# A change to a kernel

A Trainium2 kernel in raw Bass. Each change is traced through the code before it is run; then its result is given, and at the end why.

## The inputs

From the reference program:

~~~python
kernel_name = 'mk_xattn_ffn_d2_seqx_r8_cf6c20'
~~~

The reference program's inputs, by name, type and shape:

~~~text
x: float32 [2, 512, 128]
ctx_1024: float32 [2, 77, 128]
L0_xattn_Wqkv: float32 [384, 128]
L0_xattn_Wout: float32 [128, 128]
L0_xattn_b_out: float32 [128]
L0_xattn_Wgate: float32 [128, 128]
L0_xattn_b_gate: float32 [128]
L0_xattn_gamma: float32 [128]
L0_xattn_beta: float32 [128]
L0_ffn_Wg: float32 [128, 8]
L0_ffn_bg: float32 [8]
L0_ffn_W1: float32 [8, 128, 512]
L0_ffn_b1: float32 [8, 512]
L0_ffn_W2: float32 [8, 512, 128]
L0_ffn_b2: float32 [8, 128]
L1_xattn_W_Q: float32 [128, 128]
L1_xattn_b_Q: float32 [128]
L1_xattn_W_K: float32 [128, 128]
L1_xattn_b_K: float32 [128]
L1_xattn_W_V: float32 [128, 128]
L1_xattn_b_V: float32 [128]
L1_xattn_W_O: float32 [128, 128]
L1_xattn_b_O: float32 [128]
L1_ffn_router_w: float32 [8, 128]
L1_ffn_w1: float32 [8, 128, 512]
L1_ffn_w2: float32 [8, 512, 128]
~~~

## The kernel

This version passes the check below.

~~~python
import numpy as np
import concourse.bass as bass
from concourse import mybir
from contextlib import ExitStack
B, T, D = 2, 512, 128
KV = 77
H, DH = 16, 8
P = 128
TILES = B * T // P
TB = T // P
HALF = H // 2
UNITS = 2 * TILES
UB = 2 * TB
HB = HALF // 2
PAIR = 2 * P
E, K2 = 8, 2
FF = 512
FC = FF // P
SLOT = 384
SC = SLOT // P
NSLOT = E * SLOT
CAP_D = int(1.25 * B * T * K2 / E) + 1
EPS = 1e-5
SCALE = DH ** -0.5
GATE_DIV = float(np.float32(1.0) / np.float32(1.0 + 1e-6))
C_COS, C_SIN, C_BIAS, C_MASK, C_IOTA = 0, T, 2 * T, 2 * T + TB * KV, 2 * T + TB * KV + H
C_END = C_IOTA + E
R_BOUT, R_BGATE, R_BO, R_BV, R_BG, R_B2 = 0, D, 2 * D, 3 * D, 4 * D, 4 * D + E
R_END = R_B2 + E * D
V_GAMMA, V_BETA, V_BOUT, V_BQ, V_BK, V_B1 = 0, 1, 2, 3, 4, 5
V_END = V_B1 + E * FC
W_NAMES = ["q0", "q0p", "k0", "k0p", "v0", "out0", "gate0", "q1", "k1", "v1", "o1"]
def resized_bias():
    n = 128
    pos = np.arange(n, dtype=np.float64)
    dist = np.abs(pos[None, :] - pos[:, None])
    bias = np.exp(-dist * 0.1) - dist * 0.05
    def weights(out):
        inv = n / out
        at = (np.arange(out) + 0.5) * inv - 0.5
        w = np.maximum(0.0, 1.0 - np.abs(at[None, :] - np.arange(n)[:, None]) / max(inv, 1.0))
        return w / w.sum(axis=0, keepdims=True)
    return (weights(T).T @ bias @ weights(KV)).astype(np.float32)
def constants():
    c = np.zeros((P, C_END), np.float32)
    half = DH // 2
    inv_freq = 1.0 / 10000.0 ** (np.arange(0, DH, 2, dtype=np.float32) / np.float32(DH))
    freqs = np.arange(T, dtype=np.float32)[:, None] * inv_freq.astype(np.float32)[None, :]
    lane = np.arange(P) % DH
    angle = freqs[:, lane % half].T.astype(np.float32)
    c[:, C_COS:C_COS + T] = np.cos(angle.astype(np.float64))
    c[:, C_SIN:C_SIN + T] = np.where(lane[:, None] < half, -1.0, 1.0) * np.sin(angle.astype(np.float64))
    bias = resized_bias().reshape(TB, P, KV)
    c[:, C_BIAS:C_BIAS + TB * KV] = bias.transpose(1, 0, 2).reshape(P, TB * KV)
    c[:, C_MASK:C_MASK + H] = SCALE * (np.arange(P)[:, None] // DH == np.arange(H)[None, :])
    c[:, C_IOTA:C_IOTA + E] = np.arange(E)[None, :]
    return c
def two_block_kernel(nc, x, ctx, consts, sq, cols, rows, wg, wr, w1b, w2b, w1d, w2d, out):
    F32, BF16, U32 = mybir.dt.float32, mybir.dt.bfloat16, mybir.dt.uint32
    ALU = mybir.AluOpType
    ACT = mybir.ActivationFunctionType
    AX = mybir.AxisListType
    with ExitStack() as stack:
        def sb(name, shape, dt=F32):
            return stack.enter_context(nc.sbuf_tensor(name, shape, dt))
        def sem(name):
            return stack.enter_context(nc.semaphore(name))
        sent = [nc.dram_tensor(f"sent{m}", (NSLOT, D), F32, kind="Internal").ap() for m in range(2)]
        back = [nc.dram_tensor(f"back{m}", (NSLOT + 1, D), F32, kind="Internal").ap() for m in range(2)]
        cst = sb("cst", [P, C_END])
        sqw = sb("sqw", [P, len(W_NAMES), D])
        col = sb("col", [P, V_END])
        row = sb("row", [P, R_END])
        router = sb("router", [P, 2, E])
        w1 = sb("w1", [P, E, FF])
        w2 = sb("w2", [P, E, FC, D])
        zero = sb("zero", [P, SC, D])
        ident = sb("ident", [P, P])
        tri = sb("tri", [P, P], BF16)
        ones = sb("ones", [P, P], BF16)
        power = sb("power", [P, TILES])
        xres = sb("xres", [P, TILES, D])
        hid = sb("hid", [P, TILES, D])
        base = sb("base", [P, TILES, D])
        norm = sb("norm", [P, TILES, D])
        ctxs = sb("ctxs", [KV, B, D])
        ctxn = sb("ctxn", [KV, B, D])
        stats = sb("stats", [P, TILES, 6])
        mv = sb("mv", [P, TILES, 2])
        vare = sb("vare", [P, TILES])
        rstd = sb("rstd", [P, TILES])
        inT = sb("inT", [P, B, T])
        kinT = sb("kinT", [P, B, KV])
        qT = sb("qT", [P, B, T])
        ropeb = sb("ropeb", [P, T])
        kT = sb("kT", [P, B, KV])
        ropek = sb("ropek", [P, B, KV])
        kbd = sb("kbd", [P, B, H, KV])
        vpad = sb("vpad", [KV, B, H, 32])
        onepad = sb("onepad", [KV, 4, 32])
        shifted = sb("shifted", [P, 2, 2, HB, KV])
        probs = sb("probs", [P, 2, 2, HB, KV])
        peak = sb("peak", [P, 2, 2, HB])
        probT = sb("probT", [KV, 2, H, PAIR])
        attT = sb("attT", [P, B, T])
        rden = sb("rden", [P, T])
        yT = sb("yT", [P, T])
        ytok = sb("ytok", [P, TB, D])
        ztok = sb("ztok", [P, TB, D])
        logit = sb("logit", [P, TILES, E])
        top = sb("top", [P, TILES, 8])
        topi = sb("topi", [P, TILES, 8], U32)
        topf = sb("topf", [P, TILES, K2])
        pick = sb("pick", [P, TILES, K2, E])
        picked = sb("picked", [P, TILES, E], BF16)
        ranked = sb("ranked", [P, TILES, K2, E])
        rank = sb("rank", [P, TILES, K2])
        slot = sb("slot", [P, TILES, K2])
        over = sb("over", [P, TILES, K2])
        slotu = sb("slotu", [P, TILES, K2], U32)
        wdif = sb("wdif", [P, TILES])
        wexp = sb("wexp", [P, TILES])
        wden = sb("wden", [P, TILES])
        wtok = sb("wtok", [P, TILES, K2])
        xe = sb("xe", [P, E, SC, D])
        xeT = sb("xeT", [P, 2, SLOT])
        hT = sb("hT", [P, 2, FC, SLOT])
        ye = sb("ye", [P, E, SC, D])
        got = sb("got", [P, TILES, K2, D])
        ps = stack.enter_context(nc.psum_tensor("ps", [P, 8, 512], F32))
        BT, BNUM, BDEN = 4, 6, 7
        def weight(name):
            return sqw[:, W_NAMES.index(name), :]
        s_first = sem("first_loads")
        s_rows = sem("row_loads")
        s_zeroed = sem("zeroed")
        s_w = [sem(f"expert_weights{m}") for m in range(2)]
        s_set = sem("constants_set")
        s_iset = sem("ident_steps")
        s_dve = sem("dve_order")
        s_pool = sem("pool_order")
        s_act = sem("act_order")
        s_var = sem("variances")
        s_rstd = sem("rstd_ready")
        s_ctxn = sem("ctx_normed")
        s_ctxT = sem("ctx_transposed")
        s_kin = sem("kv_input")
        s_kv = sem("kv_projected")
        s_kvsb = sem("kv_in_sbuf")
        s_kvfree = sem("kv_banks_read")
        s_norm = sem("tokens_normed")
        s_inTp = sem("tokens_transposed")
        s_inT = sem("tokens_T_in_sbuf")
        s_q = sem("q_projected")
        s_qsb = sem("q_in_sbuf")
        s_sc = [sem(f"scores{m}") for m in range(2)]
        s_scfree = [sem("scores_read0")]
        s_shift = [sem(f"shifted{m}") for m in range(2)]
        s_exp = [sem(f"probs{m}") for m in range(2)]
        s_pt = [sem(f"probs_transposed{m}") for m in range(2)]
        s_ptsb = [sem(f"probsT_in_sbuf{m}") for m in range(2)]
        s_pv = [sem(f"attended{m}") for m in range(2)]
        s_att = [sem(f"attT_ready{m}") for m in range(2)]
        s_yTp = sem("yT_projected")
        s_yT = sem("yT_in_sbuf")
        s_yz = sem("y_projected")
        s_yzfree = sem("y_read")
        s_z = sem("gate_projected")
        s_zsb = sem("gate_in_sbuf")
        s_tanh = sem("gate_tanh")
        s_base = sem("base_ready")
        s_hid = [sem(f"moe_input{m}") for m in range(2)]
        s_hTp = [sem(f"moe_input_T{m}") for m in range(2)]
        s_hTsb = [sem(f"moe_input_T_sbuf{m}") for m in range(2)]
        s_log = [sem(f"logits{m}") for m in range(2)]
        s_dif = [sem(f"weight_difference{m}") for m in range(2)]
        s_wexp = [sem(f"weight_exp{m}") for m in range(2)]
        s_pick = [sem(f"picked{m}") for m in range(2)]
        s_rank = [sem(f"ranks{m}") for m in range(2)]
        s_slot = [sem(f"slots{m}") for m in range(2)]
        s_sent = [sem(f"rows_sent{m}") for m in range(2)]
        s_xe = [sem(f"expert_rows{e}") for e in range(E)]
        s_xT = [sem(f"expert_rows_T{m}") for m in range(2)]
        s_xTsb = [sem(f"expert_rows_T_sbuf{m}") for m in range(2)]
        s_up = [sem(f"expert_up{m}") for m in range(2)]
        s_silu = [sem(f"expert_silu{m}") for m in range(2)]
        s_down = [sem(f"expert_down{m}") for m in range(2)]
        s_ye = [sem(f"expert_out{m}") for m in range(2)]
        s_back = [sem(f"rows_back{m}") for m in range(2)]
        s_got = [sem(f"rows_gathered{t}") for t in range(TILES)]
        s_sum = [sem(f"block_sum{m}") for m in range(2)]
        s_out = sem("output_written")
        FIRST = 16 * 6
        CAP = [SLOT, CAP_D]
        def tiles(b):
            return range(TB * b, TB * b + TB)
        def chunk_rows(cap, c):
            return min(P, cap - P * c)
        block = stack.enter_context(nc.Block())
        @block.sync
        def _(sp):
            sp.dma_start(ctxs[:], ctx.rearrange("b k d -> k b d")).then_inc(s_first, 16)
            sp.dma_start(cst[:], consts).then_inc(s_first, 16)
            xt = x.rearrange("b (t p) d -> p (b t) d", p=P)
            sp.dma_start(xres[:, 0:TB, :], xt[:, 0:TB, :]).then_inc(s_first, 16)
            sp.dma_start(xres[:, TB:, :], xt[:, TB:, :]).then_inc(s_first, 16)
            sp.dma_start(col[:], cols).then_inc(s_first, 16)
            sp.dma_start(sqw[:], sq.rearrange("p (n d) -> p n d", d=D)).then_inc(s_first, 16)
            sp.dma_start(row[:], rows.broadcast_to([P, R_END])).then_inc(s_rows, 16)
            sp.dma_start(router[:, 0, :], wg).then_inc(s_rows, 16)
            sp.dma_start(router[:, 1, :], wr).then_inc(s_rows, 16)
            sp.dma_start(w1[:], w1b.rearrange("p (e f) -> p e f", e=E)).then_inc(s_w[0], 16)
            sp.dma_start(w2[:], w2b.rearrange("p (e c d) -> p e c d", e=E, c=FC)).then_inc(s_w[0], 16)
            sp.wait_ge(s_set, 1)
            for m in range(2):
                for e in range(E):
                    sp.dma_start(sent[m][e * SLOT:(e + 1) * SLOT, :].rearrange("(c p) d -> p c d", p=P),
                                 zero[:]).then_inc(s_zeroed, 16)
                sp.dma_start(back[m][NSLOT:NSLOT + 1, :], zero[0:1, 0, :]).then_inc(s_zeroed, 16)
            for m in range(2):
                sp.wait_ge(s_sent[m], 16 * TILES * K2)
                for e in range(E):
                    if m == 1 and e == 0:
                        sp.wait_ge(s_xT[0], E)
                    sp.dma_start(xe[:, e, :, :], sent[m][e * SLOT:(e + 1) * SLOT, :]
                                 .rearrange("(c p) d -> p c d", p=P)).then_inc(s_xe[e], 16)
                for e in range(E):
                    sp.wait_ge(s_ye[m], e + 1)
                    sp.dma_start(back[m][e * SLOT:(e + 1) * SLOT, :].rearrange("(c p) d -> p c d", p=P),
                                 ye[:, e, :, :]).then_inc(s_back[m], 16)
                if m == 0:
                    sp.wait_ge(s_down[0], E)
                    sp.dma_start(w1[:], w1d.rearrange("p (e f) -> p e f", e=E)).then_inc(s_w[1], 16)
                    sp.dma_start(w2[:], w2d.rearrange("p (e c d) -> p e c d", e=E, c=FC)).then_inc(s_w[1], 16)
            ot = out.rearrange("b (t p) d -> p (b t) d", p=P)
            for b in range(B):
                sp.wait_ge(s_sum[1], TB * (b + 1))
                sp.dma_start(ot[:, TB * b:TB * b + TB, :], xres[:, TB * b:TB * b + TB, :]).then_inc(s_out, 16)
            sp.wait_ge(s_out, 16 * B)
        @block.gpsimd
        def _(pool):
            pool.memset(zero[:], 0.0).then_inc(s_set, 1)
            pool.memset(power[:], -0.5).then_inc(s_iset, 1)
            pool.memset(ident[:], 0.0).then_inc(s_iset, 1)
            pool.memset(tri[:], 1.0).then_inc(s_iset, 1)
            pool.memset(ones[:], 1.0).then_inc(s_iset, 1)
            pool.memset(onepad[:], 0.0).then_inc(s_iset, 1)
            pool.memset(vpad[:], 0.0).then_inc(s_iset, 1)
            pool.wait_ge(s_iset, 6)
            pool.affine_select(out=ident[:], in_=ident[:], compare_op=ALU.not_equal, fill=1.0, base=0,
                               pattern=[[-1, P]], channel_multiplier=1).then_inc(s_set, 1)
            pool.affine_select(out=tri[:], in_=tri[:], compare_op=ALU.is_gt, fill=0.0, base=0,
                               pattern=[[1, P]], channel_multiplier=-1).then_inc(s_set, 1)
            for j in range(4):
                pool.memset(onepad[:, j, DH * j:DH * j + DH], 1.0).then_inc(s_set, 1)
            step = [0]
            def deviations(n, var, parts=P):
                pool.wait_ge(s_var, n)
                pool.tensor_scalar_add(vare[0:parts, var], mv[0:parts, var, 1], EPS).then_inc(s_pool, 1)
                step[0] += 1
                pool.wait_ge(s_pool, step[0])
                pool.tensor_tensor(rstd[0:parts, var], vare[0:parts, var], power[0:parts, var],
                                   ALU.pow).then_inc(s_rstd, 1)
            def send(m, b):
                pool.wait_ge(s_slot[m], b + 1)
                if b == 0:
                    pool.wait_ge(s_zeroed, 16 * 2 * (E + 1))
                for t in tiles(b):
                    for k in range(K2):
                        pool.indirect_dma_start(
                            sent[m], bass.IndirectOffsetOnAxis(ap=slotu[:, t, k:k + 1], axis=0),
                            hid[:, t, :], None, bounds_check=NSLOT - 1, oob_is_err=False).then_inc(s_sent[m], 16)
            def fetch(m):
                pool.wait_ge(s_back[m], 16 * E)
                if m == 1:
                    pool.wait_ge(s_sum[0], TILES)
                for t in range(TILES):
                    for k in range(K2):
                        pool.indirect_dma_start(
                            got[:, t, k, :], None, back[m],
                            bass.IndirectOffsetOnAxis(ap=slotu[:, t, k:k + 1], axis=0)).then_inc(s_got[t], 16)
            groups = [0]
            def next_group():
                groups[0] += 1
                return groups[0]
            deviations(next_group(), slice(0, B), KV)
            for b in range(B):
                g = slice(TB * b, TB * b + TB)
                deviations(next_group(), g)
                pool.wait_ge(s_hid[0], b + 1)
                pool.tensor_tensor(base[:, g, :], xres[:, g, :], hid[:, g, :], ALU.add).then_inc(s_base, 1)
                deviations(next_group(), g)
            for b in range(B):
                deviations(next_group(), slice(TB * b, TB * b + TB))
                send(0, b)
            fetch(0)
            for b in range(B):
                deviations(next_group(), slice(TB * b, TB * b + TB))
            for b in range(B):
                g = slice(TB * b, TB * b + TB)
                deviations(next_group(), g)
                send(1, b)
                pool.wait_ge(s_hid[1], b + 1)
                pool.tensor_tensor(base[:, g, :], xres[:, g, :], hid[:, g, :], ALU.add).then_inc(s_base, 1)
            fetch(1)
        @block.scalar
        def _(act):
            def attention(a, b):
                for u in range(UB * b, UB * b + UB + 1):
                    if u < UB * b + UB:
                        act.wait_ge(s_shift[a], u + 1)
                        if u >= 2:
                            act.wait_ge(s_pt[a], 2 * (u - 1))
                        act.activation(probs[:, u % 2], shifted[:, u % 2], ACT.Exp).then_inc(s_exp[a], 1)
                    if u > UB * b:
                        v = u - 1
                        t, half = v // 2, v % 2
                        pair = t // 2
                        if pair >= 2:
                            act.wait_ge(s_pv[a], pair - 1)
                        for i in range(2):
                            act.wait_ge(s_pt[a], 2 * v + i + 1)
                            h0 = HALF * half + HB * i
                            act.copy(probT[:, pair % 2, h0:h0 + HB, P * (t % 2):P * (t % 2) + P],
                                     ps[0:KV, BT + i, :].rearrange("p (h q) -> p h q", h=HB)).then_inc(s_ptsb[a], 1)
            def weights_exp(m, b):
                act.wait_ge(s_dif[m], b + 1)
                act.activation(wexp[:, TB * b:TB * b + TB], wdif[:, TB * b:TB * b + TB], ACT.Exp).then_inc(s_wexp[m], 1)
            def experts(m):
                for e in range(E):
                    for f in range(FC):
                        n = FC * e + f
                        act.wait_ge(s_up[m], n + 1)
                        if e >= 2:
                            act.wait_ge(s_down[m], e - 1)
                        bias = col[:, V_B1 + n:V_B1 + n + 1] if m == 0 else 0.0
                        act.activation(hT[:, e % 2, f, 0:CAP[m]], ps[:, 2 + n % 4, 0:CAP[m]], ACT.Silu,
                                       bias=bias).then_inc(s_silu[m], 1)
            act.wait_ge(s_first, FIRST)
            for b in range(B):
                attention(0, b)
                act.wait_ge(s_zsb, b + 1)
                act.activation(norm[:, TB * b:TB * b + TB, :], ztok[:], ACT.Tanh, scale=0.5).then_inc(s_tanh, 1)
                weights_exp(0, b)
            experts(0)
            for b in range(B):
                attention(1, b)
                weights_exp(1, b)
            experts(1)
        @block.vector
        def _(dve):
            order = [0]
            def link(ins):
                order[0] += 1
                ins.then_inc(s_dve, 1)
                dve.wait_ge(s_dve, order[0])
            group = [0]
            def variances(src, n, at, parts=P):
                for k in range(n):
                    last = dve.bn_stats(stats[0:parts, at + k, :], src[:, k, :])
                link(last)
                for k in range(n):
                    last = dve.bn_aggr(mv[0:parts, at + k, :], stats[0:parts, at + k, :])
                last.then_inc(s_var, 1)
                group[0] += 1
                dve.wait_ge(s_rstd, group[0])
            def normed(dst, src, n, at, parts=P):
                for k in range(n):
                    last = dve.tensor_scalar(dst[:, k, :], src[:, k, :], mv[0:parts, at + k, 0:1],
                                             rstd[0:parts, at + k:at + k + 1], ALU.subtract, ALU.mult)
                return last
            def attention(a, b):
                for u in range(UB * b, UB * b + UB):
                    t = (u // 2) % TB
                    s = ps[:, 2 * (u % 2):2 * (u % 2) + 2, 0:HB * KV].rearrange("p i (h k) -> p i h k", h=HB)
                    dst = shifted[:, u % 2]
                    dve.wait_ge(s_sc[a], u + 1)
                    if u >= 2:
                        dve.wait_ge(s_exp[a], u - 1)
                    if a == 0:
                        bias = cst[:, C_BIAS + t * KV:C_BIAS + (t + 1) * KV]
                        for i in range(2):
                            last = dve.tensor_tensor(dst[:, i], s[:, i], bias.unsqueeze(1).broadcast_to([P, HB, KV]), ALU.add)
                        last.then_inc(s_scfree[a], 1)
                        dve.wait_ge(s_scfree[a], u + 1)
                        s = dst
                    link(dve.tensor_reduce(peak[:, u % 2], s, AX.X, ALU.max))
                    last = dve.tensor_tensor(dst, s, peak[:, u % 2].unsqueeze(3).broadcast_to([P, 2, HB, KV]),
                                             ALU.subtract)
                    last.then_inc(s_shift[a], 1)
            def attended(a, b):
                dve.wait_ge(s_pv[a], 2 * (b + 1))
                link(dve.reciprocal(rden[:], ps[:, BDEN, :]))
                dve.tensor_tensor(attT[:, b, :], ps[:, BNUM, :], rden[:], ALU.mult).then_inc(s_att[a], 1)
            def keys_and_values(a):
                dve.wait_ge(s_kv, a + 1)
                kp = ps[:, 6, 0:B * KV].rearrange("p (b k) -> p b k", b=B)
                if a == 0:
                    kr = ps[:, 6, 256:256 + B * KV].rearrange("p (b k) -> p b k", b=B)
                    cos = cst[:, C_COS:C_COS + KV].unsqueeze(1).broadcast_to([P, B, KV])
                    sin = cst[:, C_SIN:C_SIN + KV].unsqueeze(1).broadcast_to([P, B, KV])
                    link(dve.tensor_tensor(kT[:], kp, cos, ALU.mult))
                    link(dve.tensor_tensor(ropek[:], kr, sin, ALU.mult))
                    link(dve.tensor_tensor(kT[:], kT[:], ropek[:], ALU.add))
                else:
                    link(dve.tensor_scalar(kT[:], kp, col[:, V_BK:V_BK + 1], None, ALU.add))
                mask = cst[:, C_MASK:C_MASK + H].unsqueeze(2).broadcast_to([P, H, KV])
                for b in range(B):
                    dve.tensor_tensor(kbd[:, b], kT[:, b, :].unsqueeze(1).broadcast_to([P, H, KV]), mask, ALU.mult)
                if a == 0:
                    dve.wait_ge(s_iset, 6)
                for b in range(B):
                    v = ps[0:KV, 7, b * D:(b + 1) * D].rearrange("p (g j d) -> p g j d", g=4, j=4)
                    for j in range(4):
                        dst = vpad[:, b, j:H:4, DH * j:DH * j + DH]
                        if a == 0:
                            last = dve.tensor_copy(dst, v[:, :, j, :])
                        else:
                            bv = row[0:KV, R_BV:R_BV + D].rearrange("p (g j d) -> p g j d", g=4, j=4)
                            last = dve.tensor_tensor(dst, v[:, :, j, :], bv[:, :, j, :], ALU.add)
                last.then_inc(s_kvsb, 1)
            def queries(a, b):
                dve.wait_ge(s_q, B * a + b + 1)
                if a == 0:
                    link(dve.tensor_tensor(qT[:, b, :], ps[:, 2 * b, :], cst[:, C_COS:C_COS + T], ALU.mult))
                    link(dve.tensor_tensor(ropeb[:], ps[:, 2 * b + 1, :], cst[:, C_SIN:C_SIN + T], ALU.mult))
                    dve.tensor_tensor(qT[:, b, :], qT[:, b, :], ropeb[:], ALU.add).then_inc(s_qsb, 1)
                else:
                    dve.tensor_scalar(qT[:, b, :], ps[:, 2 * b, :], col[:, V_BQ:V_BQ + 1], None, ALU.add)\
                       .then_inc(s_qsb, 1)
            def route(m, b):
                g = slice(TB * b, TB * b + TB)
                variances(xres[:, g, :], TB, TB * b)
                last = normed(hid[:, g, :], xres[:, g, :], TB, TB * b)
                last.then_inc(s_hid[m], 1)
                dve.wait_ge(s_hTp[m], b + 1)
                dve.tensor_copy(inT[:, b, :], ps[:, 4, :]).then_inc(s_hTsb[m], 1)
                dve.wait_ge(s_log[m], b + 1)
                lp = ps[:, 5, 0:TB * E].rearrange("p (t e) -> p t e", t=TB)
                if m == 0:
                    dve.wait_ge(s_rows, 48)
                    bg = row[:, R_BG:R_BG + E].unsqueeze(1).broadcast_to([P, TB, E])
                    link(dve.tensor_tensor(logit[:, g, :], lp, bg, ALU.add))
                    link(dve.tensor_scalar(logit[:, g, :], logit[:, g, :], GATE_DIV, None, ALU.mult))
                else:
                    link(dve.tensor_copy(logit[:, g, :], lp))
                for t in tiles(b):
                    last = dve.max(top[:, t, :], logit[:, t, :])
                link(last)
                for t in tiles(b):
                    last = dve.max_index(topi[:, t, :], top[:, t, :], logit[:, t, :])
                dve.tensor_tensor(wdif[:, g], top[:, g, 1], top[:, g, 0], ALU.subtract).then_inc(s_dif[m], 1)
                link(last)
                link(dve.tensor_copy(topf[:, g, :], topi[:, g, 0:K2]))
                iota = cst[:, C_IOTA:C_IOTA + E].unsqueeze(1).unsqueeze(1).broadcast_to([P, TB, K2, E])
                link(dve.tensor_tensor(pick[:, g], topf[:, g, :].unsqueeze(3).broadcast_to([P, TB, K2, E]), iota,
                                       ALU.is_equal))
                dve.tensor_tensor(picked[:, g, :], pick[:, g, 0, :], pick[:, g, 1, :], ALU.add).then_inc(s_pick[m], 1)
                dve.wait_ge(s_wexp[m], b + 1)
                link(dve.tensor_scalar(wden[:, g], wexp[:, g], 1.0, None, ALU.add))
                link(dve.reciprocal(wtok[:, g, 0], wden[:, g]))
                link(dve.tensor_tensor(wtok[:, g, 1], wexp[:, g], wtok[:, g, 0], ALU.mult))
                dve.wait_ge(s_rank[m], b + 1)
                rp = ps[:, 7, TB * b * E:(TB * b + TB) * E].rearrange("p (t e) -> p t e", t=TB)
                link(dve.tensor_tensor(ranked[:, g], pick[:, g], rp.unsqueeze(2).broadcast_to([P, TB, K2, E]), ALU.mult))
                link(dve.tensor_reduce(rank[:, g, :], ranked[:, g], AX.X, ALU.add))
                link(dve.tensor_scalar(over[:, g, :], rank[:, g, :], float(CAP[m]), float(NSLOT), ALU.is_ge, ALU.mult))
                link(dve.scalar_tensor_tensor(out=slot[:, g, :], in0=topf[:, g, :], scalar=float(SLOT),
                                              in1=rank[:, g, :], op0=ALU.mult, op1=ALU.add))
                link(dve.tensor_tensor(slot[:, g, :], slot[:, g, :], over[:, g, :], ALU.add))
                dve.tensor_scalar(slotu[:, g, :], slot[:, g, :], float(NSLOT), None, ALU.min).then_inc(s_slot[m], 1)
            def experts(m):
                for e in range(E + 1):
                    if e < E:
                        dve.wait_ge(s_xT[m], e + 1)
                        if e >= 2:
                            dve.wait_ge(s_up[m], FC * (e - 1))
                        dve.tensor_copy(xeT[:, e % 2, 0:CAP[m]], ps[:, e % 2, 0:CAP[m]]).then_inc(s_xTsb[m], 1)
                    if e >= 1:
                        o = e - 1
                        dve.wait_ge(s_down[m], o + 1)
                        if m == 1 and o == 0:
                            dve.wait_ge(s_back[0], 16 * E)
                        for c in range(SC):
                            n = chunk_rows(CAP[m], c)
                            src = ps[0:n, 6 + o % 2, c * P:(c + 1) * P]
                            if m == 0:
                                last = dve.tensor_tensor(ye[0:n, o, c, :], src,
                                                         row[0:n, R_B2 + o * D:R_B2 + (o + 1) * D], ALU.add)
                            else:
                                last = dve.tensor_copy(ye[0:n, o, c, :], src)
                        last.then_inc(s_ye[m], 1)
            def combine(m, t):
                src = xres if m == 0 else base
                dve.wait_ge(s_got[t], 16 * K2 * (m + 1))
                if m == 1 and t % TB == 0:
                    dve.wait_ge(s_base, B + t // TB + 1)
                link(dve.scalar_tensor_tensor(out=norm[:, t, :], in0=got[:, t, 0, :], scalar=wtok[:, t, 0:1],
                                              in1=src[:, t, :], op0=ALU.mult, op1=ALU.add))
                last = dve.scalar_tensor_tensor(out=xres[:, t, :], in0=got[:, t, 1, :], scalar=wtok[:, t, 1:2],
                                                in1=norm[:, t, :], op0=ALU.mult, op1=ALU.add)
                last.then_inc(s_sum[m], 1)
            dve.wait_ge(s_first, FIRST)
            variances(ctxs[:], B, 0, KV)
            normed(ctxn[:], ctxs[:], B, 0, KV).then_inc(s_ctxn, 1)
            dve.wait_ge(s_ctxT, 1)
            dve.tensor_scalar(kinT[:], ps[:, 0, 0:B * KV].rearrange("p (b k) -> p b k", b=B),
                              col[:, V_GAMMA:V_GAMMA + 1], col[:, V_BETA:V_BETA + 1], ALU.mult, ALU.add)\
               .then_inc(s_kin, 1)
            for b in range(B):
                g = slice(TB * b, TB * b + TB)
                variances(xres[:, g, :], TB, TB * b)
                last = normed(hid[:, g, :], xres[:, g, :], TB, TB * b)
                last.then_inc(s_hid[0], 1)
                dve.wait_ge(s_hid[0], b + 1)
                variances(hid[:, g, :], TB, TB * b)
                normed(norm[:, g, :], hid[:, g, :], TB, TB * b).then_inc(s_norm, 1)
                if b == 0:
                    keys_and_values(0)
                dve.wait_ge(s_inTp, b + 1)
                dve.tensor_scalar(inT[:, b, :], ps[:, 4 + b, :], col[:, V_GAMMA:V_GAMMA + 1],
                                  col[:, V_BETA:V_BETA + 1], ALU.mult, ALU.add).then_inc(s_inT, 1)
                queries(0, b)
            dve.wait_ge(s_rows, 48)
            for b in range(B):
                g = slice(TB * b, TB * b + TB)
                attention(0, b)
                attended(0, b)
                dve.wait_ge(s_yTp, b + 1)
                dve.tensor_scalar(yT[:], ps[:, 4, :], col[:, V_BOUT:V_BOUT + 1], None, ALU.add).then_inc(s_yT, 1)
                dve.wait_ge(s_yz, b + 1)
                bout = row[:, R_BOUT:R_BOUT + D].unsqueeze(1).broadcast_to([P, TB, D])
                bgate = row[:, R_BGATE:R_BGATE + D].unsqueeze(1).broadcast_to([P, TB, D])
                link(dve.tensor_tensor(ytok[:], ps[:, 0, :].rearrange("p (t d) -> p t d", t=TB), bout, ALU.add))
                link(dve.tensor_tensor(ytok[:], ytok[:], hid[:, g, :], ALU.subtract))
                dve.wait_ge(s_z, b + 1)
                dve.tensor_tensor(ztok[:], ps[:, 1, :].rearrange("p (t d) -> p t d", t=TB), bgate, ALU.add)\
                   .then_inc(s_zsb, 1)
                dve.wait_ge(s_tanh, b + 1)
                link(dve.scalar_tensor_tensor(out=ytok[:], in0=norm[:, g, :], scalar=1.0, in1=ytok[:],
                                              op0=ALU.add, op1=ALU.mult))
                dve.wait_ge(s_base, b + 1)
                link(dve.scalar_tensor_tensor(out=xres[:, g, :], in0=ytok[:], scalar=0.5, in1=base[:, g, :],
                                              op0=ALU.mult, op1=ALU.add))
                route(0, b)
            experts(0)
            for t in range(TILES):
                combine(0, t)
                if t % TB == TB - 1:
                    b = t // TB
                    g = slice(TB * b, TB * b + TB)
                    dve.wait_ge(s_sum[0], t + 1)
                    variances(xres[:, g, :], TB, TB * b)
                    normed(norm[:, g, :], xres[:, g, :], TB, TB * b).then_inc(s_norm, 1)
            dve.wait_ge(s_ctxT, 2)
            dve.tensor_copy(kinT[:], ps[:, 0, 0:B * KV].rearrange("p (b k) -> p b k", b=B)).then_inc(s_kin, 1)
            keys_and_values(1)
            for b in range(B):
                dve.wait_ge(s_inTp, B + b + 1)
                dve.tensor_copy(inT[:, b, :], ps[:, 4 + b, :]).then_inc(s_inT, 1)
                queries(1, b)
            for b in range(B):
                g = slice(TB * b, TB * b + TB)
                attention(1, b)
                attended(1, b)
                dve.wait_ge(s_yz, B + b + 1)
                bo = row[:, R_BO:R_BO + D].unsqueeze(1).broadcast_to([P, TB, D])
                link(dve.tensor_tensor(ytok[:], ps[:, 0, :].rearrange("p (t d) -> p t d", t=TB), bo, ALU.add))
                link(dve.tensor_tensor(xres[:, g, :], xres[:, g, :], ytok[:], ALU.add))
                route(1, b)
            experts(1)
            for t in range(TILES):
                combine(1, t)
        @block.tensor
        def _(pe):
            def transposed(bank, src, n, parts=P):
                for k in range(n):
                    last = pe.matmul(ps[:, bank, k * parts:(k + 1) * parts], src(k), ident[0:parts, 0:parts],
                                     start=True, stop=True, is_transpose=True)
                return last
            def scores(a, u):
                b, t = u // UB, (u // 2) % TB
                if u >= 2:
                    pe.wait_ge(s_scfree[0] if a == 0 else s_shift[1], u - 1)
                for i in range(2):
                    h0 = HALF * (u % 2) + HB * i
                    last = pe.matmul(ps[:, 2 * (u % 2) + i, 0:HB * KV], qT[:, b, t * P:(t + 1) * P],
                                     kbd[:, b, h0:h0 + HB, :].rearrange("p h k -> p (h k)"), start=True, stop=True)
                last.then_inc(s_sc[a], 1)
            def transpose_probs(a, u):
                pe.wait_ge(s_exp[a], u + 1)
                for i in range(2):
                    if u >= 1:
                        pe.wait_ge(s_ptsb[a], 2 * (u - 1) + i + 1)
                    for h in range(HB):
                        last = pe.matmul(ps[0:KV, BT + i, h * P:(h + 1) * P], probs[:, u % 2, i, h, :], ident[:],
                                         start=True, stop=True, is_transpose=True)
                    last.then_inc(s_pt[a], 1)
            def attend(a, pair):
                b = pair // 2
                pe.wait_ge(s_ptsb[a], 8 * (pair + 1))
                q = slice(PAIR * (pair % 2), PAIR * (pair % 2) + PAIR)
                for bank, lhs in ((BNUM, None), (BDEN, onepad)):
                    for j in range(4):
                        for g in range(4):
                            h = 4 * g + j
                            w = vpad[:, b, h, :] if lhs is None else lhs[:, j, :]
                            last = pe.matmul(ps[32 * g:32 * g + 32, bank, q], w, probT[:, pair % 2, h, :],
                                             start=(j == 0), stop=(j == 3))
                last.then_inc(s_pv[a], 1)
            def attention(a, b):
                u0 = UB * b
                if b == 1:
                    pe.wait_ge(s_att[a], b)
                scores(a, u0)
                for u in range(u0, u0 + UB):
                    if u + 1 < u0 + UB:
                        scores(a, u + 1)
                    transpose_probs(a, u)
                    if u == u0 + 4:
                        attend(a, 2 * b)
                attend(a, 2 * b + 1)
            def route(m, b):
                pe.wait_ge(s_hid[m], (B if m == 0 else 0) + b + 1)
                transposed(4, lambda k: hid[:, TB * b + k, :], TB).then_inc(s_hTp[m], 1)
                pe.wait_ge(s_hTsb[m], b + 1)
                if m == 0:
                    pe.wait_ge(s_rows, 48)
                for k in range(TB):
                    last = pe.matmul(ps[:, 5, k * E:(k + 1) * E], inT[:, b, k * P:(k + 1) * P], router[:, m, :],
                                     start=True, stop=True)
                last.then_inc(s_log[m], 1)
                pe.wait_ge(s_pick[m], b + 1)
                for t in tiles(b):
                    for s in range(t + 1):
                        last = pe.matmul(ps[:, 7, t * E:(t + 1) * E], tri[:] if s == t else ones[:], picked[:, s, :],
                                         start=(s == 0), stop=(s == t))
                last.then_inc(s_rank[m], 1)
            def experts(m):
                cap = CAP[m]
                pe.wait_ge(s_w[m], 32)
                pe.wait_ge(s_slot[m], B)
                def rows_in(e):
                    pe.wait_ge(s_xe[e], 16 * (m + 1))
                    if e >= 2:
                        pe.wait_ge(s_xTsb[m], e - 1)
                    for c in range(SC):
                        n = chunk_rows(cap, c)
                        last = pe.matmul(ps[:, e % 2, c * P:c * P + n], xe[0:n, e, c, :], ident[0:n, 0:n],
                                         start=True, stop=True, is_transpose=True)
                    last.then_inc(s_xT[m], 1)
                def up(e):
                    pe.wait_ge(s_xTsb[m], e + 1)
                    for f in range(FC):
                        n = FC * e + f
                        if n >= 4:
                            pe.wait_ge(s_silu[m], n - 3)
                        pe.matmul(ps[:, 2 + n % 4, 0:cap], w1[:, e, f * P:(f + 1) * P], xeT[:, e % 2, 0:cap],
                                  start=True, stop=True).then_inc(s_up[m], 1)
                def down(e):
                    pe.wait_ge(s_silu[m], FC * (e + 1))
                    if e >= 2:
                        pe.wait_ge(s_ye[m], e - 1)
                    for c in range(SC):
                        n = chunk_rows(cap, c)
                        for f in range(FC):
                            last = pe.matmul(ps[0:n, 6 + e % 2, c * P:(c + 1) * P], hT[:, e % 2, f, c * P:c * P + n],
                                             w2[:, e, f, :], start=(f == 0), stop=(f == FC - 1))
                    last.then_inc(s_down[m], 1)
                rows_in(0)
                for e in range(E + 1):
                    if e + 1 < E:
                        rows_in(e + 1)
                    if e < E:
                        up(e)
                    if e >= 1:
                        down(e - 1)
            def project_kv(a):
                pe.wait_ge(s_kin, a + 1)
                names = (("k0", 0), ("k0p", 256)) if a == 0 else (("k1", 0),)
                for name, at in names:
                    pe.matmul(ps[:, 6, at:at + B * KV], weight(name), kinT[:].rearrange("p b k -> p (b k)"),
                              start=True, stop=True)
                for b in range(B):
                    last = pe.matmul(ps[0:KV, 7, b * D:(b + 1) * D], kinT[:, b, :], weight(f"v{a}"),
                                     start=True, stop=True)
                last.then_inc(s_kv, 1)
            def project_q(a, b):
                pe.wait_ge(s_norm, B * a + b + 1)
                transposed(4 + b, lambda k: norm[:, TB * b + k, :], TB).then_inc(s_inTp, 1)
                pe.wait_ge(s_inT, B * a + b + 1)
                last = pe.matmul(ps[:, 2 * b, :], weight(f"q{a}"), inT[:, b, :], start=True, stop=True)
                if a == 0:
                    last = pe.matmul(ps[:, 2 * b + 1, :], weight("q0p"), inT[:, b, :], start=True, stop=True)
                last.then_inc(s_q, 1)
            pe.wait_ge(s_first, FIRST)
            pe.wait_ge(s_set, 7)
            pe.wait_ge(s_ctxn, 1)
            transposed(0, lambda k: ctxn[:, k, :], B, KV).then_inc(s_ctxT, 1)
            project_kv(0)
            for b in range(B):
                project_q(0, b)
            pe.wait_ge(s_qsb, B)
            pe.wait_ge(s_kvsb, 1)
            for b in range(B):
                attention(0, b)
                pe.wait_ge(s_att[0], b + 1)
                pe.wait_ge(s_ptsb[0], 2 * UB * (b + 1))
                pe.matmul(ps[:, 4, :], weight("out0"), attT[:, b, :], start=True, stop=True).then_inc(s_yTp, 1)
                for k in range(TB):
                    last = pe.matmul(ps[:, 0, k * D:(k + 1) * D], attT[:, b, k * P:(k + 1) * P], weight("out0"),
                                     start=True, stop=True)
                last.then_inc(s_yz, 1)
                pe.wait_ge(s_yT, b + 1)
                for k in range(TB):
                    last = pe.matmul(ps[:, 1, k * D:(k + 1) * D], yT[:, k * P:(k + 1) * P], weight("gate0"),
                                     start=True, stop=True)
                last.then_inc(s_z, 1)
                route(0, b)
            experts(0)
            pe.wait_ge(s_ye[0], E)
            transposed(0, lambda k: ctxs[:, k, :], B, KV).then_inc(s_ctxT, 1)
            project_kv(1)
            for b in range(B):
                project_q(1, b)
            pe.wait_ge(s_qsb, 2 * B)
            pe.wait_ge(s_kvsb, 2)
            for b in range(B):
                attention(1, b)
                pe.wait_ge(s_att[1], b + 1)
                for k in range(TB):
                    last = pe.matmul(ps[:, 0, k * D:(k + 1) * D], attT[:, b, k * P:(k + 1) * P], weight("o1"),
                                     start=True, stop=True)
                last.then_inc(s_yz, 1)
                pe.wait_ge(s_ptsb[1], 2 * UB * (b + 1))
                route(1, b)
            experts(1)
def partner(w):
    return w.reshape(D, H, 2, DH // 2)[:, :, ::-1, :].reshape(D, D)
def kernel(x, ctx_1024, L0_xattn_Wqkv, L0_xattn_Wout, L0_xattn_b_out, L0_xattn_Wgate, L0_xattn_b_gate,
           L0_xattn_gamma, L0_xattn_beta, L0_ffn_Wg, L0_ffn_bg, L0_ffn_W1, L0_ffn_b1, L0_ffn_W2, L0_ffn_b2,
           L1_xattn_W_Q, L1_xattn_b_Q, L1_xattn_W_K, L1_xattn_b_K, L1_xattn_W_V, L1_xattn_b_V,
           L1_xattn_W_O, L1_xattn_b_O, L1_ffn_router_w, L1_ffn_w1, L1_ffn_w2):
    import concourse.bacc as bacc
    from concourse.bass_utils import run_bass_kernel_spmd
    a = {k: np.asarray(v) for k, v in locals().items() if k not in ("bacc", "run_bass_kernel_spmd")}
    wqkv = a["L0_xattn_Wqkv"]
    wq, wk, wv = wqkv[:D].T, wqkv[D:2 * D].T, wqkv[2 * D:].T
    square = [wq, partner(wq), wk, partner(wk), wv, a["L0_xattn_Wout"].T, a["L0_xattn_Wgate"].T,
              a["L1_xattn_W_Q"], a["L1_xattn_W_K"], a["L1_xattn_W_V"], a["L1_xattn_W_O"]]
    b1 = a["L0_ffn_b1"].reshape(E * FC, P).T
    cols = [a["L0_xattn_gamma"][:, None], a["L0_xattn_beta"][:, None], a["L0_xattn_b_out"][:, None],
            a["L1_xattn_b_Q"][:, None], a["L1_xattn_b_K"][:, None], b1]
    rows = [a["L0_xattn_b_out"], a["L0_xattn_b_gate"], a["L1_xattn_b_O"], a["L1_xattn_b_V"], a["L0_ffn_bg"],
            a["L0_ffn_b2"].reshape(-1)]
    def up(w):
        return w.transpose(1, 0, 2).reshape(P, E * FF)
    def down(w):
        return w.reshape(E, FC, P, D).transpose(2, 0, 1, 3).reshape(P, E * FC * D)
    arrays = {
        "x": a["x"], "ctx": a["ctx_1024"], "consts": constants(), "square": np.concatenate(square, axis=1),
        "cols": np.concatenate(cols, axis=1), "rows": np.concatenate(rows)[None, :],
        "wg": a["L0_ffn_Wg"], "wr": a["L1_ffn_router_w"].T,
        "w1b": up(a["L0_ffn_W1"]), "w2b": down(a["L0_ffn_W2"]),
        "w1d": up(a["L1_ffn_w1"]), "w2d": down(a["L1_ffn_w2"]),
    }
    arrays = {k: np.ascontiguousarray(v) for k, v in arrays.items()}
    nc = bacc.Bacc("TRN2", target_bir_lowering=False, num_devices=1)
    args = [nc.dram_tensor(k, v.shape, mybir.dt.from_np(v.dtype), kind="ExternalInput").ap() for k, v in arrays.items()]
    out = nc.dram_tensor("out", (B, T, D), mybir.dt.float32, kind="ExternalOutput").ap()
    two_block_kernel(nc, *args, out)
    r = run_bass_kernel_spmd(nc, [arrays], core_ids=[0])
    return r.results[0]["out"]
~~~

## The check

Each version is built for the chip and then run in the instruction-level simulator with its race detector on. The run must end, and the outputs must be finite and agree with the reference within bounds. A version can fail by a data race, a semaphore race, a deadlock, NaN or inf, wrong values, a read of memory that it has not written, or a refusal by the build. The simulator fills memory that was never written with NaN and refuses most reads of bytes that still belong to an earlier tile.

## Change 1, to the kernel above

~~~diff
--- before.py
+++ after.py
@@ -127,6 +127,10 @@
         hT = sb("hT", [P, 2, FC, SLOT])
         ye = sb("ye", [P, E, SC, D])
         got = sb("got", [P, TILES, K2, D])
+        most = sb("most", [P, 1])
+        mostu = sb("mostu", [P, 1], U32)
+        wover = sb("wover", [P, TILES, E])
+        overh = hT[:].rearrange("p a f s -> p (a f s)")[:, 0:FC * T].rearrange("p (f t) -> p f t", f=FC)
         ps = stack.enter_context(nc.psum_tensor("ps", [P, 8, 512], F32))
         BT, BNUM, BDEN = 4, 6, 7
         def weight(name):
@@ -189,6 +193,12 @@
         s_back = [sem(f"rows_back{m}") for m in range(2)]
         s_got = [sem(f"rows_gathered{t}") for t in range(TILES)]
         s_sum = [sem(f"block_sum{m}") for m in range(2)]
+        s_most = sem("fullest_expert")
+        s_oorder = sem("overflow_order")
+        s_oup = sem("overflow_up")
+        s_osilu = sem("overflow_silu")
+        s_odown = sem("overflow_down")
+        s_osum = sem("overflow_summed")
         s_out = sem("output_written")
         FIRST = 16 * 6
         CAP = [SLOT, CAP_D]
@@ -196,6 +206,9 @@
             return range(TB * b, TB * b + TB)
         def chunk_rows(cap, c):
             return min(P, cap - P * c)
+        def overflows(eng):
+            eng.wait_ge(s_most, 1)
+            return eng.If(eng.value_load(mostu[0:1, 0:1], min_val=0, max_val=B * T) > SLOT)
         block = stack.enter_context(nc.Block())
         @block.sync
         def _(sp):
@@ -230,6 +243,7 @@
                                  ye[:, e, :, :]).then_inc(s_back[m], 16)
                 if m == 0:
                     sp.wait_ge(s_down[0], E)
+                    sp.wait_ge(s_sum[0], 1)
                     sp.dma_start(w1[:], w1d.rearrange("p (e f) -> p e f", e=E)).then_inc(s_w[1], 16)
                     sp.dma_start(w2[:], w2d.rearrange("p (e c d) -> p e c d", e=E, c=FC)).then_inc(s_w[1], 16)
             ot = out.rearrange("b (t p) d -> p (b t) d", p=P)
@@ -343,17 +357,27 @@
                 act.activation(norm[:, TB * b:TB * b + TB, :], ztok[:], ACT.Tanh, scale=0.5).then_inc(s_tanh, 1)
                 weights_exp(0, b)
             experts(0)
+            with overflows(act):
+                for e in range(E):
+                    for b in range(B):
+                        for f in range(FC):
+                            n = B * e + b
+                            act.wait_ge(s_oup, FC * n + f + 1)
+                            if f == 0 and n >= 1:
+                                act.wait_ge(s_odown, n)
+                            act.activation(overh[:, f, :], ps[:, f, :], ACT.Silu,
+                                           bias=col[:, V_B1 + FC * e + f:V_B1 + FC * e + f + 1]).then_inc(s_osilu, 1)
             for b in range(B):
                 attention(1, b)
                 weights_exp(1, b)
             experts(1)
         @block.vector
         def _(dve):
-            order = [0]
-            def link(ins):
-                order[0] += 1
-                ins.then_inc(s_dve, 1)
-                dve.wait_ge(s_dve, order[0])
+            order = {s_dve: 0, s_oorder: 0}
+            def link(ins, on=s_dve):
+                order[on] += 1
+                ins.then_inc(on, 1)
+                dve.wait_ge(on, order[on])
             group = [0]
             def variances(src, n, at, parts=P):
                 for k in range(n):
@@ -464,6 +488,9 @@
                 rp = ps[:, 7, TB * b * E:(TB * b + TB) * E].rearrange("p (t e) -> p t e", t=TB)
                 link(dve.tensor_tensor(ranked[:, g], pick[:, g], rp.unsqueeze(2).broadcast_to([P, TB, K2, E]), ALU.mult))
                 link(dve.tensor_reduce(rank[:, g, :], ranked[:, g], AX.X, ALU.add))
+                if m == 0 and b == B - 1:
+                    link(dve.tensor_reduce(most[:], ps[:, 7, TILES * E:TILES * E + E], AX.X, ALU.max))
+                    dve.tensor_copy(mostu[:], most[:]).then_inc(s_most, 1)
                 link(dve.tensor_scalar(over[:, g, :], rank[:, g, :], float(CAP[m]), float(NSLOT), ALU.is_ge, ALU.mult))
                 link(dve.scalar_tensor_tensor(out=slot[:, g, :], in0=topf[:, g, :], scalar=float(SLOT),
                                               in1=rank[:, g, :], op0=ALU.mult, op1=ALU.add))
@@ -544,6 +571,25 @@
                                               op0=ALU.mult, op1=ALU.add))
                 route(0, b)
             experts(0)
+            with overflows(dve):
+                link(dve.tensor_tensor(ranked[:], pick[:], over[:].unsqueeze(3).broadcast_to([P, TILES, K2, E]),
+                                       ALU.mult), s_oorder)
+                link(dve.tensor_tensor(ranked[:], ranked[:], wtok[:].unsqueeze(3).broadcast_to([P, TILES, K2, E]),
+                                       ALU.mult), s_oorder)
+                link(dve.tensor_tensor(wover[:], ranked[:, :, 0, :], ranked[:, :, 1, :], ALU.add), s_oorder)
+                link(dve.tensor_scalar(wover[:], wover[:], 1.0 / NSLOT, None, ALU.mult), s_oorder)
+                for e in range(E):
+                    b2 = row[:, R_B2 + e * D:R_B2 + (e + 1) * D].unsqueeze(1).broadcast_to([P, TB, D])
+                    for b in range(B):
+                        dve.wait_ge(s_odown, B * e + b + 1)
+                        dve.tensor_tensor(ytok[:], ps[:, 4, :].rearrange("p (t d) -> p t d", t=TB), b2, ALU.add)\
+                           .then_inc(s_osum, 1)
+                        dve.wait_ge(s_osum, B * e + b + 1)
+                        for k in range(TB):
+                            t = TB * b + k
+                            last = dve.scalar_tensor_tensor(out=xres[:, t, :], in0=ytok[:, k, :], scalar=wover[:, t, e:e + 1],
+                                                            in1=xres[:, t, :], op0=ALU.mult, op1=ALU.add)
+                        link(last, s_oorder)
             for t in range(TILES):
                 combine(0, t)
                 if t % TB == TB - 1:
@@ -635,6 +681,10 @@
                     for s in range(t + 1):
                         last = pe.matmul(ps[:, 7, t * E:(t + 1) * E], tri[:] if s == t else ones[:], picked[:, s, :],
                                          start=(s == 0), stop=(s == t))
+                if m == 0 and b == B - 1:
+                    for t in range(TILES):
+                        last = pe.matmul(ps[:, 7, TILES * E:TILES * E + E], ones[:], picked[:, t, :],
+                                         start=(t == 0), stop=(t == TILES - 1))
                 last.then_inc(s_rank[m], 1)
             def experts(m):
                 cap = CAP[m]
@@ -719,6 +769,23 @@
                 route(0, b)
             experts(0)
             pe.wait_ge(s_ye[0], E)
+            with overflows(pe):
+                for e in range(E):
+                    for b in range(B):
+                        n = B * e + b
+                        for f in range(FC):
+                            if n >= 1:
+                                pe.wait_ge(s_osilu, FC * (n - 1) + f + 1)
+                            pe.matmul(ps[:, f, :], w1[:, e, f * P:(f + 1) * P], inT[:, b, :], start=True, stop=True)\
+                              .then_inc(s_oup, 1)
+                        pe.wait_ge(s_osilu, FC * (n + 1))
+                        if n >= 1:
+                            pe.wait_ge(s_osum, n)
+                        for k in range(TB):
+                            for f in range(FC):
+                                last = pe.matmul(ps[:, 4, k * P:(k + 1) * P], overh[:, f, k * P:(k + 1) * P],
+                                                 w2[:, e, f, :], start=(f == 0), stop=(f == FC - 1))
+                        last.then_inc(s_odown, 1)
             transposed(0, lambda k: ctxs[:, k, :], B, KV).then_inc(s_ctxT, 1)
             project_kv(1)
             for b in range(B):
~~~

### Trace

1. Hunks in order.
- Names: `most`, `mostu`, `wover`, and `overh`, a view of `hT`.
- Six semaphores: `s_most`, `s_oorder`, `s_oup`, `s_osilu`, `s_odown`, `s_osum`.
- `overflows(eng)`: wait, register load of `mostu[0:1, 0:1]`, branch on `> SLOT`.
- Sync: `sp.wait_ge(s_sum[0], 1)` before the second weights load.
- ACT: conditional Silu loop, banks 0 to 3 into `overh`.
- DVE: `link` takes a semaphore.
- DVE `route(0,1)`: maximum over bank 7 columns 64:72, then `mostu`.
- DVE: conditional sums through `ranked`, `wover`, `ytok`, bank 4 and `xres`.
- PE `route(0,1)`: eight matmuls into bank 7 columns 64:72.
- PE: conditional up and down projections into banks 0 to 3 and bank 4.

2. Space. In fp32 words, constants through `router` take 1356+1408+37+1544+16 = 4361. The weights take 8192, `zero` to `power` 648, the four token buffers 4096, and context and statistics 592. `inT` to `ropek` take 3022, `kbd`, `vpad` and `onepad` 3616, `shifted`, `probs` and `peak` 2480, and `probT` 8192. `attT` to `ztok` take 3072, routing 600, and `xe`, `xeT`, `hT`, `ye`, `got` 12032. The sum is 50903 words, or 203612 bytes. The growth is 4+4+256 bytes. The Trainium skill's SBUF page gives about 208 KiB usable (212992), so about 9 KB remains, enough for small padding.

3. View. `hT` holds 2·4·384 = 3072 words per partition, and `overh` takes the first 2048 as [P,4,512]. The merged dimensions are contiguous, so the slice stays inside the row.

4. Count matmuls. Does `start=(t == 0)` on columns 64:72 harm the ranks? The rank groups fill columns 0:64, and the last ends at `stop=(s == t)` for t=7 before the count begins. The Trainium skill's PSUM page says the first matmul clears written bits, not data. No rank group remains open, so the ranks survive. The count group opens once and adds eight `picked` tiles. Tiles 0 to 3 come from `route(0,0)` and tiles 4 to 7 precede `s_pick[0]` = 2. `last.then_inc(s_rank[m], 1)` now sits on the final count matmul, and matmuls complete in program order, so the DVE read after `s_rank[0] >= 2` sees everything.

5. Maximum. `most` is written through `link`, then `tensor_copy(mostu[:], most[:])` increments `s_most`. Can PE overwrite bank 7 during the reduce? Its next write is `down(1)`, behind `pe.wait_ge(s_slot[m], B)`. The slot instruction follows the linked reduce, which closes this. The operands are one PSUM input and an SBUF [P,1] output. Counts are integers up to 1024, exact in fp32 and within `max_val=B * T`.

6. Branch agreement. PE, ACT and DVE each wait for `s_most >= 1` and read the same word, which is written once, so they take the same side. If skipped, none of the five inner semaphores moves, and every wait on them is inside a branch. Does the static `link` count break on a skip? Inside, each link uses `s_oorder`; outside, `s_dve` keeps its own count in `order`. That closes it. The definitions of `value_load` and `eng.If` are not printed, so nothing is drawn from them.

7. Overflow entry. PE first passes `s_ye[0] >= 8`, so DVE has read banks 0, 1, 6 and 7 for the last time. `down(7)` waited for `s_silu[0] >= 32`, so ACT has read banks 2 to 5. Banks 0 to 4 are free. `overh` overlaps `hT` read by `down(6)` and `down(7)`, but ACT's first write waits for `s_oup >= 1`, raised after those reads had reached `s_ye`.

8. Overflow loops.
- n=0: PE raises `s_oup` to 4, then waits for `s_osilu >= 4`. ACT waits for 1, 2, 3, 4 and raises `s_osilu` to 4. PE writes bank 4 and sets `s_odown` to 1. DVE waits for 1, writes `ytok` and sets `s_osum` to 1.
- n=1: PE waits for `s_osilu` 1 to 4, already met. ACT at f=0 waits for `s_odown >= 1`, so PE has finished reading `overh`. PE then waits for `s_osilu >= 8` and `s_osum >= 1`, so DVE has left bank 4.
- n=8 (e=4, b=0): up is 36, silu 36, down wait 8, `s_osum` 8.
- n=15: `s_oup` 64, `s_osilu` 64, `s_osum` wait 15, `s_odown` 16, `s_osum` 16.
No cycle appears, and each semaphore has one incrementing engine.

9. DVE data. Is `ytok` overwritten while the four `xres` updates read it? `link(last, s_oorder)` holds the queue until the fourth finishes; the skill describes the VectorE queue as strict FIFO. The read of `ytok` is behind `s_osum`. The next expert's update of the same `xres` tile is also behind a link. The preparatory products are linked one by one, and `pick`, `over` and `wtok` retain both batches' block-0 values.

10. Values. A rank is the count of earlier picks, so `is_ge` 384 fires exactly when an expert has more than 384 picks, matching `> SLOT`. `over` is 3072 or 0, and multiplication by `1.0 / NSLOT` restores the weight to rounding. The overflow slot clamps to 3072, the zero row of `back`, so the gather adds nothing twice. `inT` holds transposed `hid` for both batches, W1, b1, W2 and b2 have the right index, and `combine(0, t)` takes `xres` as its source. The sum is complete.

11. Weight reload. Can `w1d` arrive while PE reads `w1`? `s_sum[0] >= 1` comes from `combine(0,0)`, after DVE has waited for `s_odown >= 16`. Can this wait hang? The combine needs `s_got[0]`, which needs `s_back[0] >= 128`, and Sync issued those eight transfers beforehand. It closes.

12. Exit. PE has seen `s_osilu >= 64` before rewriting bank 0. Bank 4 is rewritten in `project_q(1,0)` behind `s_norm >= 3`, after all DVE overflow reads. DVE rewrites `inT` behind `s_inTp >= 3`, after PE's overflow reads. ACT's `hT` writes in `experts(1)` come still later. Pool's second `base` sum waits for `s_hid[1]`, after the `xres` updates.

13. Weighing. No fault is found on either branch side. The riskiest new access is the block-1 weight load over `w1` and `w2`, closed by `sp.wait_ge(s_sum[0], 1)`. The remaining doubt is the unprinted branch and load calls. The forecast is that the version passes.

Verdict before the run: it passes the check (chance of passing: 84 in 100).

### Result

The version passed the check.

## Why change 1 passed

A near version deadlocked:

~~~text
DeadlockException: Deadlock detected!
simulate(): machine quiescent with 62 timeline(s) still parked — deadlock:
  core 0 I-109: parked on SemWait { wait: SyncWait { sync_type: semaphore, id: 196, ant_name: Some("block_sum0"), wait_mode: sem_ge_imm, wait_value: Some(1), wait_reg: None }, receive_overhead_ns: 0 }
  core 0 I-1591: parked on SemWait { wait: SyncWait { sync_type: semaphore, id: 107, ant_name: Some("dve_order"), wait_mode: sem_ge_imm, wait_value: Some(90), wait_reg: None }, receive_overhead_ns: 7 }
[cut]
~~~

From that version to this one:

~~~diff
--- before.py
+++ after.py
@@ -195,4 +195,5 @@
         s_sum = [sem(f"block_sum{m}") for m in range(2)]
         s_most = sem("fullest_expert")
+        s_oorder = sem("overflow_order")
         s_oup = sem("overflow_up")
         s_osilu = sem("overflow_silu")
@@ -373,9 +374,9 @@
         @block.vector
         def _(dve):
-            order = [0]
-            def link(ins):
-                order[0] += 1
-                ins.then_inc(s_dve, 1)
-                dve.wait_ge(s_dve, order[0])
+            order = {s_dve: 0, s_oorder: 0}
+            def link(ins, on=s_dve):
+                order[on] += 1
+                ins.then_inc(on, 1)
+                dve.wait_ge(on, order[on])
             group = [0]
             def variances(src, n, at, parts=P):
@@ -573,9 +574,9 @@
             with overflows(dve):
                 link(dve.tensor_tensor(ranked[:], pick[:], over[:].unsqueeze(3).broadcast_to([P, TILES, K2, E]),
-                                       ALU.mult))
+                                       ALU.mult), s_oorder)
                 link(dve.tensor_tensor(ranked[:], ranked[:], wtok[:].unsqueeze(3).broadcast_to([P, TILES, K2, E]),
-                                       ALU.mult))
-                link(dve.tensor_tensor(wover[:], ranked[:, :, 0, :], ranked[:, :, 1, :], ALU.add))
-                link(dve.tensor_scalar(wover[:], wover[:], 1.0 / NSLOT, None, ALU.mult))
+                                       ALU.mult), s_oorder)
+                link(dve.tensor_tensor(wover[:], ranked[:, :, 0, :], ranked[:, :, 1, :], ALU.add), s_oorder)
+                link(dve.tensor_scalar(wover[:], wover[:], 1.0 / NSLOT, None, ALU.mult), s_oorder)
                 for e in range(E):
                     b2 = row[:, R_B2 + e * D:R_B2 + (e + 1) * D].unsqueeze(1).broadcast_to([P, TB, D])
@@ -589,5 +590,5 @@
                             last = dve.scalar_tensor_tensor(out=xres[:, t, :], in0=ytok[:, k, :], scalar=wover[:, t, e:e + 1],
                                                             in1=xres[:, t, :], op0=ALU.mult, op1=ALU.add)
-                        link(last)
+                        link(last, s_oorder)
             for t in range(TILES):
                 combine(0, t)
~~~

The easiest break is the `link` count around a runtime branch. `order` advances while the program is built, even for `with overflows(dve):` code that is skipped when run. In the near version those links also counted `s_dve`.

Before the branch the DVE code makes 69 links: 12 up to the queries, 16 in attention, 2 in `attended`, 8 in the gate sums, 30 in two routes and 1 for `most`. The branch holds 4 + 16 = 20, so the first link of `combine(0, 0)` waits for 90, as the message prints: `dve_order`, value 90. With the branch skipped the count is only 70 there. The skip is inferred from this match. `block_sum0` then never reaches 1, which parks Sync at `sp.wait_ge(s_sum[0], 1)`.

`order = {s_dve: 0, s_oorder: 0}` and `link(last, s_oorder)` keep the branch's count on its own semaphore, which nothing waits on outside. The other inner semaphores, `s_oup`, `s_osilu`, `s_odown` and `s_osum`, are likewise waited on only inside. The rule comes from the code and the message: an absolute wait after a branch must not count increments made only inside it. The inputs that take the branch were, by the same inference, not run.

On a chip. No chip run of this version is shown, and a pass in the simulator leaves that open.

The trace in hindsight. The forecast was right. Step 6 decided it: it asked "Does the static `link` count break on a skip?" and closed it with the separate `s_oorder` count, the exact difference from the near version. Recounted, the space sum is 50903 words, 203612 bytes, plus 264 of growth, and the last loop trip ends at 64, 64, 16 and 16. The pass settles the doubt about `eng.If` and `value_load` for building and, likely, for the skipped side. Steps 7 to 10 on the taken side rest on the code alone; that side was likely not run.

To carry over. When instructions with semaphore increments move into a runtime branch, check every later absolute wait on the same semaphore with the branch skipped as well as taken, counting what the builder's own counter added.
